# A change to a kernel

A Trainium2 kernel in Tile for eight cores. Each change is traced through the code before it is run; then its result is given, and at the end why.

## The inputs

From the reference program:

~~~python
kernel_name = 'mk_macaron_d1_jaxref_r4_a535d3'
~~~

The reference program's inputs, by name, type and shape, before any split over the cores:

~~~text
L0_attn_x: bfloat16 [1, 4096, 256]
L0_attn_WQ: bfloat16 [16, 16, 256]
L0_attn_WK: bfloat16 [16, 16, 256]
L0_attn_WV: bfloat16 [16, 16, 256]
L0_attn_WO: bfloat16 [16, 256, 16]
L0_ffn_W_exp: bfloat16 [256, 1024]
L0_ffn_b_exp: bfloat16 [1024]
L0_ffn_up_weights: bfloat16 [10, 512, 2, 2]
L0_ffn_up_bias: bfloat16 [1024]
L0_ffn_down_weights: bfloat16 [10, 512, 2, 2]
L0_ffn_W_con: bfloat16 [1024, 256]
L0_ffn_b_con: bfloat16 [256]
L0_ffn_down_bias: bfloat16 [256]
~~~

## The kernel

This version passes the check below.

~~~python
import numpy as np
import ml_dtypes
from concourse import mybir
import concourse.bass as bass
BF = mybir.dt.bfloat16
F32 = mybir.dt.float32
AF = mybir.ActivationFunctionType
ALU = mybir.AluOpType
SAFE = 57600.0
GROUP = [list(range(8))]
ALL8 = ("core_a", "core_b", "hbm")
EPS = 1e-5
def input_shard_spec():
    return {
        "L0_ffn_W_exp": (None, ALL8),
        "L0_ffn_b_exp": (ALL8,),
        "L0_ffn_up_bias": (ALL8,),
    }
def _bf(a):
    return np.ascontiguousarray(a).astype(ml_dtypes.bfloat16)
def _tables():
    p = np.arange(64)
    i = np.arange(128)
    rep = np.zeros((64, 14, 128), np.float32)
    for k in range(7):
        for ik in range(2):
            rep[:, 2 * k + ik, :] = ((p[:, None] >> k) == (i[None, :] >> (k + 1))) & (((i[None, :] >> k) & 1) == ik)
    msk = np.zeros((64, 128), np.float32)
    off = 0
    for k in range(7):
        s = 1 << k
        msk[:, off:off + s] = (p[:, None] & (s - 1)) == np.arange(s)[None, :]
        off += s
    fold = np.concatenate([rep.reshape(64, -1), msk], axis=1)
    ident = np.eye(128, dtype=np.float32)
    hmask = ((i[:, None] // 16) == np.arange(8)[None, :]).astype(np.float32)
    gen = np.concatenate([ident, hmask], axis=1)
    r = np.arange(128)
    causal = np.zeros((8, 128, 16), np.float32)
    sel = np.zeros((8, 128, 8), np.float32)
    for c in range(8):
        causal[c] = r[:, None] <= (16 * c + np.arange(16))[None, :]
        sel[c, :, c] = 1.0
    core = np.concatenate([causal, sel], axis=2)
    e16 = np.zeros((16, 8, 128), np.float32)
    for b in range(8):
        e16[b, b, :] = 1.0
        e16[8 + b, b, :] = 1.0
    past = np.zeros((8, 128, 8, 128), np.float32)
    p8, u16 = r // 16, r % 16
    for c in range(8):
        for t in range(8):
            past[c, :, t, :] = np.where((t < p8)[:, None] | ((t == p8)[:, None] & (r[None, :] <= (16 * c + u16)[:, None])), 0.0, -1e30)
    return _bf(fold), _bf(gen), _bf(core), _bf(e16.reshape(16, 1024)), _bf(past.reshape(8, 128, 1024))
def _zero_fill(eng, ap):
    eng.memset(ap, 0.0)
def kernel(tc, ins, outs):
    nc = tc.nc
    v, s, g, pe = nc.vector, nc.scalar, nc.gpsimd, nc.tensor
    ET = mybir.EngineType
    x = ins["L0_attn_x"]
    out = outs[0]
    t_fold, t_gen, t_core, t_e16, t_past = _tables()
    d_past = nc.inline_tensor(t_past, name="c_past")
    d_fold = nc.inline_tensor(t_fold, name="c_fold")
    d_gen = nc.inline_tensor(t_gen, name="c_gen")
    d_core = nc.inline_tensor(t_core, name="c_core")
    d_e16 = nc.inline_tensor(t_e16, name="c_esel")
    pid = nc.partition_id()
    with (
        tc.sbuf_pool(name="w", bufs=1) as wp,
        tc.sbuf_pool(name="a", bufs=2) as ap,
        tc.psum_pool(name="ps", bufs=2) as pp,
    ):
        def big():
            return pp.tile([128, 1536], F32, name="psS", tag="S", bufs=2)
        def misc(dt=F32, tag="m"):
            return pp.tile([128, 512 if dt == F32 else 1024], dt, name="psM", tag=tag, bufs=1)
        def bcast(dst, src, pat="R p f -> S p R f", **kw):
            return (dst, src, pat, kw)
        def gather(*items):
            with tc.collective(replica_groups=GROUP, shared_outs=[d[:] for d, _, _, _ in items], sems=len(items)) as cc:
                incs = [cc.remote_dma_broadcast_einops(d[:], sr, remote_sem=r, repeat=pat, **kw)
                        for r, (d, sr, pat, kw) in zip(cc.sems, items)]
                for r, inc, (d, _, _, _) in zip(cc.sems, incs, items):
                    cc.wait_inc(r, inc, acquire=[d[:]])
        wlo = wp.tile([64, 2, 7, 4], BF, name="wlo")
        for ud, nm in enumerate(("up", "down")):
            srcv = ins[f"L0_ffn_{nm}_weights"][0:7].rearrange("k (c p) a b -> c p k (a b)", c=8)
            nc.sync.dma_start(out=wlo[:, ud, :, :], in_=srcv[bass.ds(pid, 1)].rearrange("o p k e -> (o p) k e"))
        fold = wp.tile([64, 15 * 128], BF, name="fold", tag="r3")
        s.dma_start(out=fold[:], in_=d_fold[:, :])
        gen = wp.tile([128, 136], BF, name="gen")
        g.dma_start(out=gen[:], in_=d_gen[:, :])
        ident = gen[:, 0:128]
        hmask = gen[:, 128:136]
        wexp = wp.tile([128, 2, 128], BF, name="wexp")
        s.dma_start(out=wexp[:], in_=ins["L0_ffn_W_exp"][:, :].rearrange("(h p) i -> p h i", p=128))
        wexpT = wp.tile([128, 258], BF, name="wexpT")
        g.dma_start(out=wexpT[:, 256:257], in_=ins["L0_ffn_b_exp"][:].unsqueeze(1))
        whi = wp.tile([128, 2, 12, 4], BF, name="whi")
        for ud, nm in enumerate(("up", "down")):
            srcv = ins[f"L0_ffn_{nm}_weights"][7:10].rearrange("k (n p) a b -> p (k n) (a b)", p=128)
            g.dma_start(out=whi[:, ud, :, :], in_=srcv)
        core = wp.tile([128, 24], BF, name="core")
        nc.sync.dma_start(out=core[:], in_=d_core[bass.ds(pid, 1)].rearrange("o p f -> (o p) f"))
        causal = core[:, 0:16]
        sel = core[:, 16:24]
        xt = wp.tile([128, 4, 256], BF, name="xt")
        xv = x[0].rearrange("(i t c u) d -> i t c u d", i=4, t=8, c=8, u=16)
        for i in range(4):
            nc.sync.dma_start(out=xt[:, i, :], in_=xv[i, :, bass.ds(pid, 1), :, :])
        wcon = wp.tile([128, 8, 256], BF, name="wcon", tag="r0")
        g.dma_start(out=wcon[:], in_=ins["L0_ffn_W_con"][:, :].rearrange("(b p) n -> p b n", p=128))
        ub = wp.tile([128, 1], BF, name="ub")
        g.dma_start(out=ub[:], in_=ins["L0_ffn_up_bias"][:].unsqueeze(1))
        wqkv = wp.tile([128, 3, 2, 256], BF, name="wqkv", tag="r4")
        for j, nm in enumerate(("WQ", "WK", "WV")):
            nc.sync.dma_start(out=wqkv[:, j, :, :], in_=ins[f"L0_attn_{nm}"].rearrange("h k d -> (h k) d").rearrange("(m p) d -> p m d", p=128))
        brow = wp.tile([128, 256], BF, name="brow")
        v.memset(brow[:], 0.0)
        nc.sync.dma_start(out=brow[0:1, :], in_=ins["L0_ffn_b_con"][:].unsqueeze(0))
        nc.sync.dma_start(out=brow[1:2, :], in_=ins["L0_ffn_down_bias"][:].unsqueeze(0))
        esel = wp.tile([128, 1024], BF, name="esel")
        v.memset(esel[:], 0.0)
        nc.sync.dma_start(out=esel[0:16, :], in_=d_e16[:, :])
        wup = wp.tile([128, 8, 260], BF, name="wup")
        wdn = wp.tile([128, 8, 256], BF, name="wdn")
        bias16 = wp.tile([128, 128], BF, name="bias16")
        ones = wp.tile([128, 128], BF, name="ones")
        sq = [wp.tile([128, 4, 128], BF, name=f"sq{i}") for i in range(4)]
        nm = wp.tile([8, 4, 4], F32, name="nm")
        flag = wp.tile([128, 1], mybir.dt.int32, name="flag")
        expo = wp.tile([128, 4], F32, name="expo")
        hmf = wp.tile([128, 8], F32, name="hmf")
        wT = wp.tile([128, 3, 2, 256], BF, name="wT")
        woT = wp.tile([128, 2, 256], BF, name="woT")
        pdg = [wp.tile([128, 16, 128], BF, name=f"pdg{t}") for t in range(8)]
        x1 = [wp.tile([128, 256], F32, name=f"x1_{i}") for i in range(4)]
        x2 = [wp.tile([128, 256], F32, name=f"x2_{i}") for i in range(4)]
        qm = [wp.tile([128, 2, 8, 128], BF, name=f"qm{i}") for i in range(4)]
        kraw = [wp.tile([128, 8, 256], BF, name=f"kraw{i}") for i in range(4)]
        kall = [wp.tile([128, 2, 8, 128], BF, name=f"kall{i}") for i in range(4)]
        vall = [wp.tile([128, 8, 272], BF, name=f"vall{i}") for i in range(4)]
        xnT1 = [wp.tile([128, 2, 128], BF, name=f"xnT1_{i}") for i in range(4)]
        gT1 = [[wp.tile([128, 4, 128], BF, name=f"gT1_{i}_{q}") for q in range(2)] for i in range(4)]
        vl = [wp.tile([128, 16, 17], BF, name=f"vl{i}") for i in range(2)]
        def stats(src, mv):
            st = ap.tile([128, 6], F32, name="st", tag="st")
            v.bn_stats(st[:], src)
            v.bn_aggr(mv, st[:])
        def rstd_of(var, n):
            rs = ap.tile([128, n], F32, name="rs", tag="rs")
            ve = ap.tile([128, n], F32, name="ve", tag="ve")
            v.tensor_scalar(ve[:], var, EPS, None, op0=ALU.add)
            g.tensor_tensor(rs[:], ve[:], expo[:, 0:n], op=ALU.pow)
            return rs
        def norm(src, mean, rs):
            xn = ap.tile([128, 256], BF, name="xn", tag="xn")
            v.tensor_scalar(xn[:], src, mean, rs, op0=ALU.subtract, op1=ALU.mult)
            return xn
        def transp(xn, p):
            for h in range(2):
                pe.transpose(p[:, 128 * h:128 * (h + 1)], xn[:, 128 * h:128 * (h + 1)], ident)
        def two(p):
            return p[:, 0:256].rearrange("p (a b) -> p a b", a=2)
        def up_bias(ph, q):
            pe.matmul(ph[:, 0:512], lhsT=bias16[:], rhs=esel[:, 512 * q:512 * (q + 1)], start=True, stop=False, skip_group_check=True)
        def up_bank(xnT, ph, q, b0, b1, bias=True, first=True):
            for b in range(b0, b1):
                for h in range(2):
                    pe.matmul(ph[:, 128 * b:128 * (b + 1)], lhsT=wup[:, 4 * q + b, 128 * h:128 * (h + 1)], rhs=xnT[:, h, :],
                              start=(first and b == 0 and h == 0), stop=(not bias and b == 3 and h == 1), skip_group_check=True)
            if b1 == 4 and bias:
                pe.matmul(ph[:, 0:512], lhsT=bias16[:], rhs=esel[:, 512 * q:512 * (q + 1)], start=False, stop=True, skip_group_check=True)
        def down(gT, py, b0=0, b1=8):
            if b0 == 0:
                pe.matmul(py, lhsT=ones[:], rhs=brow[:], start=True, stop=False)
            for b in range(b0, b1):
                pe.matmul(py, lhsT=gT[b // 4][:, b % 4, :], rhs=wdn[:, b, :], start=False, stop=(b == 7))
        def warm(ps, n, k=128):
            for _ in range(n):
                pe.matmul(ps[:, 1024:1152], lhsT=ones[0:k, :], rhs=ones[0:k, :], start=True, stop=True, skip_group_check=True)
        def wide(ps, n):
            for _ in range(n):
                pe.matmul(ps[:, 1024:1536], lhsT=ones[:], rhs=esel[:, 0:512], start=True, stop=True, skip_group_check=True)
        with tc.manual_schedule(engines={ET.PE, ET.Activation, ET.DVE, ET.Pool}):
            s.preload_act_table(AF.Gelu)
            v.memset(ones[:], 1.0)
            idle = big()
            warm(idle, 30, 64)
            v.memset(bias16[:], 0.0)
            v.memset(expo[:], -0.5)
            for k in range(2):
                v.memset(vl[k][:, :, 16:17], 1.0)
            yT = wp.tile([128, 258], BF, name="yT")
            v.memset(yT[:, 257:258], 0.0)
            wul = wp.tile([128, 260], BF, name="wul")
            v.memset(wul[:, 258:260], 0.0)
            v.tensor_copy(hmf[:], hmask)
            pt = misc(BF)
            for h in range(2):
                pe.transpose(pt[:, 128 * h:128 * (h + 1)], wexp[:, h, :], ident)
            s.copy(wexpT[:, 0:256], pt[:, 0:256])
            mlo = [wp.tile([128, 128], BF, name=f"mlo{u}") for u in range(2)]
            mch = [wp.tile([128, 128], F32, name=f"mch{u}") for u in range(2)]
            mbase = 15 * 128 - 128
            def lowmat(u, fps, between=None):
                off = 0
                offs = []
                for k in range(7):
                    S = 1 << k
                    xk = wp.tile([64, S, 4], BF, name=f"xk{u}{k}")
                    v.tensor_tensor(xk[:], fold[:, mbase + S - 1:mbase + 2 * S - 1].unsqueeze(2).broadcast_to([64, S, 4]),
                                    wlo[:, u, k, :].unsqueeze(1).broadcast_to([64, S, 4]), op=ALU.mult)
                    xf = xk[:].rearrange("p b (e i) -> p (b e) i", i=2)
                    for ik in range(2):
                        pe.matmul(fps[:, off:off + 2 * S], lhsT=fold[:, (2 * k + ik) * 128:(2 * k + ik + 1) * 128],
                                  rhs=xf[:, :, ik], start=(ik == 0), stop=(ik == 1))
                    if k < 5:
                        warm(idle, 1, 64)
                    offs.append(off)
                    off += 2 * S
                if between:
                    between()
                cur, nxt = mch
                v.tensor_copy(cur[:, 0:2], fps[:, 0:2])
                for k in range(1, 7):
                    S = 1 << k
                    f = fps[:, offs[k]:offs[k] + 2 * S].rearrange("p (l e) -> p e l", e=2)
                    dst = (mlo[u] if k == 6 else nxt)[:, 0:2 * S].rearrange("p (e l) -> p e l", e=2)
                    v.tensor_tensor(dst, f, cur[:, 0:S].unsqueeze(1).broadcast_to([128, 2, S]), op=ALU.mult)
                    cur, nxt = nxt, cur
            lowmat(0, misc(tag="acc"))
            warm(idle, 24)
            h7 = whi[:, :, 0:4, :].rearrange("p u n (e i) -> p u n e i", e=2)
            h8 = whi[:, :, 4:8, :].rearrange("p u n (e i) -> p u n e i", e=2)
            h9 = whi[:, :, 8:12, :].rearrange("p u n (e i) -> p u n e i", e=2)
            chi = wp.tile([128, 2, 8, 8], F32, name="chi")
            c78 = wp.tile([128, 2, 8, 4], F32, name="c78")
            def chipath(u):
                for i9 in range(2):
                    for i8 in range(2):
                        c0 = 2 * i8 + 4 * i9
                        o = c78[:, u, c0:c0 + 2, :].rearrange("p i (b a) -> p i b a", b=2)
                        w7 = h7[:, u, i8 + 2 * i9, :, :].rearrange("p a i -> p i a").unsqueeze(2).broadcast_to([128, 2, 2, 2])
                        w8 = h8[:, u, 2 * i9:2 * i9 + 2, :, i8].rearrange("p a b -> p b a").unsqueeze(1).broadcast_to([128, 2, 2, 2])
                        g.tensor_tensor(o, w7, w8, op=ALU.mult)
                for i9 in range(2):
                    for j9 in range(2):
                        o = chi[:, u, 4 * i9:4 * i9 + 4, 4 * j9:4 * j9 + 4]
                        w9 = h9[:, u, :, j9, i9].unsqueeze(1).broadcast_to([128, 4, 4])
                        g.tensor_tensor(o, c78[:, u, 4 * i9:4 * i9 + 4, :], w9, op=ALU.mult)
            def wtrans(j, pq):
                for dh in range(2):
                    for m in range(2):
                        o = 512 * j + 256 * dh + 128 * m
                        pe.transpose(pq[:, o:o + 128], wqkv[:, j, m, 128 * dh:128 * (dh + 1)], ident)
            def wcopy(j, pq):
                s.copy(wT[:, j, :, :], pq[:, 512 * j:512 * (j + 1)].rearrange("p (a b) -> p a b", a=2))
            tmpc = wp.tile([128, 2, 8, 8], F32, name="tmpc")
            cown = wp.tile([128, 2, 8], F32, name="cown")
            selu = sel.unsqueeze(1).broadcast_to([128, 8, 8])
            def own(u):
                src = chi[:, u, :, :] if u == 0 else chi[:, u, :, :].rearrange("p a b -> p b a")
                v.tensor_tensor(tmpc[:, u, :, :], src, selu, op=ALU.mult)
                v.tensor_reduce(cown[:, u, :], tmpc[:, u, :, :], axis=mybir.AxisListType.X, op=ALU.add)
            chipath(0)
            for t in range(1, 5):
                _zero_fill(g, pdg[t][:, :, 0:16 * t])
            py = misc()
            pe.matmul(py[:, 0:257], lhsT=mlo[0][:], rhs=wexpT[:, 0:257], start=True, stop=True)
            warm(idle, 16)
            mv1 = wp.tile([128, 4, 2], F32, name="mv1")
            stats(xt[:, 0, :], mv1[:, 0, :])
            v.tensor_copy(yT[:, 0:257], py[:, 0:257])
            yall = wp.tile([128, 8, 258], BF, name="yall", tag="r1")
            cm = tc.collective(replica_groups=GROUP, shared_outs=[yall[:], wup[:], wdn[:]], sems=3)
            cc = cm.__enter__()
            def send(k, dst, src):
                inc = cc.remote_dma_broadcast_einops(dst[:], src, remote_sem=cc.sems[k], repeat="R p f -> S p R f")
                cc.wait_inc(cc.sems[k], inc, acquire=[dst[:]])
            send(0, yall, yT[:])
            own(0)
            diag = [wp.tile([128, 128], BF, name=f"diag{c}") for c in range(8)]
            for c in range(8):
                if c < 3:
                    v.tensor_scalar(diag[c][:], ident, cown[:, 0, c:c + 1], None, op0=ALU.mult)
                else:
                    s.activation(diag[c][:], ident, AF.Copy, scale=cown[:, 0, c:c + 1])
            chipath(1)
            _zero_fill(g, pdg[5][:, :, 0:80])
            rs1 = []
            bsum = wp.tile([128, 1], F32, name="bsum")
            zsb = wp.tile([128, 256], BF, name="zsb")
            dd = [wp.tile([128, n, 128], BF, name=f"diagd{k}", tag=f"og{k}") for k, n in enumerate((3, 5))]
            diag2 = [dd[0][:, c, :] if c < 3 else dd[1][:, c - 3, :] for c in range(8)]
            pu = misc()
            pbi = big()
            pz = []
            def between():
                own(1)
                for c in range(8):
                    if c < 3:
                        v.tensor_scalar(diag2[c], ident, cown[:, 1, c:c + 1], None, op0=ALU.mult)
                    else:
                        s.activation(diag2[c], ident, AF.Copy, scale=cown[:, 1, c:c + 1])
                stats(xt[:, 1, :], mv1[:, 1, :])
                rs1.append(rstd_of(mv1[:, 0:2, 1], 2))
                warm(idle, 6)
                for c in range(8):
                    pe.matmul(pbi[:, 0:1], lhsT=diag[c][:], rhs=yall[:, c, 256:257], start=(c == 0), stop=(c == 7))
                v.tensor_tensor(bsum[:], pbi[:, 0:1], ub[:], op=ALU.add)
                v.tensor_copy(wul[:, 256:257], bsum[:])
                v.tensor_tensor(wul[:, 257:258], bsum[:], wul[:, 256:257], op=ALU.subtract)
                for h in range(2):
                    for c in range(8):
                        pe.matmul(pu[:, 128 * h:128 * (h + 1)], lhsT=yall[:, c, 128 * h:128 * (h + 1)], rhs=diag[c][:], start=(c == 0), stop=(c == 7), skip_group_check=True)
                s.copy(wul[:, 0:256], pu[:, 0:256])
                send(1, wup, wul[:])
                pz.append(big())
                for c in range(8):
                    pe.matmul(pz[0][:, 0:256], lhsT=diag2[c], rhs=wcon[:, c, :], start=(c == 0), stop=(c == 7))
            lowmat(1, misc(tag="acc"), between)
            psl = pp.tile([128, 3072], BF, name="psL", tag="S", bufs=2)
            pwt = pp.tile([128, 3072], BF, name="psW", tag="S", bufs=2)
            wtrans(1, pwt)
            s.copy(zsb[:], pz[0][:, 0:256])
            wcopy(1, pwt)
            pd = misc(BF, tag="acc")
            pe.transpose(pd[:, 0:128], mlo[1][:], ident)
            mdT = wp.tile([128, 128], BF, name="mdT")
            v.tensor_copy(mdT[:], pd[:, 0:128])
            pw = misc()
            pe.matmul(pw[:, 0:256], lhsT=mdT[:], rhs=zsb[:], start=True, stop=True)
            wdl = wp.tile([128, 256], BF, name="wdl", tag="r6")
            s.copy(wdl[:], pw[:, 0:256])
            send(2, wdn, wdl[:])
            cm.__exit__(None, None, None)
            won = wp.tile([128, 2, 16, 16], BF, name="won", tag="r6")
            for m in range(2):
                nc.sync.dma_start(out=won[:, m, :, :], in_=ins["L0_attn_WO"][:, 128 * m:128 * (m + 1), :].rearrange("h p v -> p h v"))
            def ln1_norm(i):
                return norm(xt[:, i, :], mv1[:, i, 0:1], rs1[i // 2][:, i % 2:i % 2 + 1])
            def ln1_T(i, xn, p):
                transp(xn, p)
                v.tensor_copy(xnT1[i][:], two(p))
            ln1_T(0, ln1_norm(0), psl)
            for j in (2, 0):
                wtrans(j, pwt)
            for j in (2, 0):
                wcopy(j, pwt)
            bcol = wp.tile([128, 2, 8], BF, name="bcol")
            v.tensor_copy(bcol[:], wup[:, :, 256:258].rearrange("p b e -> p e b"))
            for t in range(6, 8):
                _zero_fill(g, pdg[t][:, :, 0:16 * t])
            def run(gen_, n=99):
                for _ in range(n):
                    if next(gen_, 0) == 0:
                        break
            def up_gelu(i):
                for q in range(2):
                    ph = big()
                    up_bank(xnT1[i], ph[:, 0:512], q, 0, 4)
                    s.activation(gT1[i][q][:], ph[:, 0:512].rearrange("p (a b) -> p a b", a=4), AF.Gelu)
                    yield
            pb = misc(BF)
            pe.transpose(pb[0:16, 0:128], bcol[:].rearrange("p e b -> p (e b)"), ident)
            v.tensor_copy(bias16[0:16, :], pb[0:16, 0:128])
            xn1 = ln1_norm(1)
            for i in (2, 3):
                stats(xt[:, i, :], mv1[:, i, :])
            rs1.append(rstd_of(mv1[:, 2:4, 1], 2))
            ug = [up_gelu(i) for i in range(4)]
            run(ug[0])
            ln1_T(1, xn1, misc(BF, "acc"))
            bfull = wp.tile([128, 8], F32, name="bfull")
            v.tensor_tensor(bfull[:], wup[:, :, 256], wup[:, :, 257], op=ALU.add)
            def qkv(i, tags=("m", "m"), hook=None):
                py = misc(tag=tags[0])
                for b in range(0, 6, 2):
                    down(gT1[i], py[:, 0:256], b, b + 2)
                    yield
                down(gT1[i], py[:, 0:256], 6, 8)
                v.scalar_tensor_tensor(x1[i][:], py[:, 0:256], 0.5, xt[:, i, :], op0=ALU.mult, op1=ALU.add)
                mv = ap.tile([128, 2], F32, name="mv", tag="mv")
                stats(x1[i][:], mv[:])
                rs = rstd_of(mv[:, 1:2], 1)
                if hook:
                    hook()
                xn = norm(x1[i][:], mv[:, 0:1], rs[:, 0:1])
                for _ in range(1 if i == 1 else 2):
                    yield
                p = misc(BF, tag=tags[1])
                transp(xn, p)
                xnT = ap.tile([128, 2, 128], BF, name="xnT2", tag="xnT2")
                v.tensor_copy(xnT[:], two(p))
                yield
                keep = []
                def squares():
                    g.tensor_tensor(sq[i][:, 0:2, :], keep[0][:], keep[0][:], op=ALU.mult)
                    g.tensor_tensor(sq[i][:, 2:4, :], kl[:].rearrange("p (a b) -> p a b", a=2), kl[:].rearrange("p (a b) -> p a b", a=2), op=ALU.mult)
                def qpart():
                    pq = misc(tag=tags[0])
                    for m in range(2):
                        for h in range(2):
                            pe.matmul(pq[:, 128 * m:128 * (m + 1)], lhsT=wT[:, 0, h, 128 * m:128 * (m + 1)], rhs=xnT[:, h, :], start=(h == 0), stop=(h == 1))
                    ql = ap.tile([128, 2, 128], BF, name="ql", tag="ql")
                    v.tensor_copy(ql[:], two(pq))
                    keep.append(ql)
                    for h in range(8):
                        if i == 0 and h < 2:
                            s.activation(qm[i][:, :, h, :], ql[:], AF.Copy, scale=hmf[:, h:h + 1])
                        else:
                            v.tensor_scalar(qm[i][:, :, h, :], ql[:], hmf[:, h:h + 1], None, op0=ALU.mult)
                        if i > 0 and h % 3 == 2:
                            yield
                if i > 0:
                    yield from qpart()
                    yield
                kl = ap.tile([128, 256], BF, name="kl", tag="kl")
                pk = misc(tag=tags[0])
                for m in range(2):
                    for h in range(2):
                        pe.matmul(pk[:, 128 * m:128 * (m + 1)], lhsT=wT[:, 1, h, 128 * m:128 * (m + 1)], rhs=xnT[:, h, :], start=(h == 0), stop=(h == 1))
                v.tensor_copy(kl[:], pk[:, 0:256])
                yield
                pv = misc(tag=tags[1])
                for h in range(2):
                    pe.matmul(pv[:, 0:256], lhsT=xnT[:, h, :], rhs=wT[:, 2, h, :], start=(h == 0), stop=(h == 1))
                vli = vl[i % 2]
                (s.copy if i == 0 else v.tensor_copy)(vli[:, :, 0:16], pv[:, 0:256].rearrange("p (a b) -> p a b", a=16))
                gather(bcast(kraw[i], kl[:]),
                       bcast(vall[i], vli[:].rearrange("p a b -> p (a b)"), "R (t u) f -> S (R u) t f", sizes=dict(t=8, u=16)))
                if i > 0:
                    squares()
                yield
                if i == 0:
                    for _ in qpart():
                        pass
                    squares()
            def place_k(i):
                for m in range(2):
                    v.tensor_copy(kall[i][:, m, :, :].rearrange("p t (r u) -> p t r u", r=8),
                                  kraw[i][:, :, 128 * m:128 * (m + 1)].rearrange("p r (t u) -> p t r u", t=8))
            def rest_T():
                p = misc(BF, "acc")
                for i in (2, 3):
                    for h in range(2):
                        pe.transpose(p[:, 256 * (i - 2) + 128 * h:256 * (i - 2) + 128 * (h + 1)], xn23[i - 2][:, 128 * h:128 * (h + 1)], ident)
                for i in (2, 3):
                    v.tensor_copy(xnT1[i][:], p[:, 256 * (i - 2):256 * (i - 1)].rearrange("p (a b) -> p a b", a=2))
            q0 = qkv(0, ("m", "acc"), rest_T)
            q1 = qkv(1)
            run(q0, 3)
            xn23 = [ln1_norm(i) for i in (2, 3)]
            run(q0, 1)
            run(ug[1])
            run(q0, 2)
            run(ug[2], 1)
            run(q0, 2)
            run(ug[2])
            run(q0)
            run(ug[3])
            s.preload_act_table(AF.Exp)
            place_k(0)
            run(q1, 4)
        def norms(i):
            pn = misc()
            pe.matmul(pn[0:8, 0:512], lhsT=hmask, rhs=sq[i][:].rearrange("p a b -> p (a b)"), start=True, stop=True)
            v.tensor_reduce(nm[:, i, :], pn[0:8, 0:512].rearrange("p (j f) -> p j f", j=4), axis=mybir.AxisListType.X, op=ALU.max)
            yield
        def verdict():
            nmx = wp.tile([8, 4], F32, name="nmx")
            v.tensor_reduce(nmx[:], nm[:].rearrange("p i j -> p j i"), axis=mybir.AxisListType.X, op=ALU.max)
            nall = wp.tile([8, 8, 4], F32, name="nall")
            gather(bcast(nall, nmx[:]))
            nch = wp.tile([8, 4], F32, name="nch")
            v.tensor_reduce(nch[:], nall[:].rearrange("p r j -> p j r"), axis=mybir.AxisListType.X, op=ALU.max)
            prod = wp.tile([8, 2], F32, name="prod")
            v.tensor_tensor(prod[:], nch[:, 0:2], nch[:, 2:4], op=ALU.mult)
            ok = wp.tile([8, 2], BF, name="ok")
            v.tensor_scalar(ok[:], prod[:], SAFE, None, op0=ALU.is_le)
            for _ in range(6):
                yield
            pn = misc()
            pe.matmul(pn[:, 0:2], lhsT=ones[0:8, :], rhs=ok[:], start=True, stop=True)
            cnt = wp.tile([128, 1], F32, name="cnt")
            v.tensor_reduce(cnt[:], pn[:, 0:2], axis=mybir.AxisListType.X, op=ALU.add)
            v.tensor_scalar(flag[:], cnt[:], 15.5, None, op0=ALU.is_lt)
            yield
        def wo_rows():
            pq = misc(BF)
            for hh in range(2):
                for m in range(2):
                    pe.transpose(pq[:, 256 * hh + 128 * m:256 * hh + 128 * (m + 1)], won[:, m, 8 * hh:8 * (hh + 1), :].rearrange("p a b -> p (a b)"), ident)
            v.tensor_copy(woT[:], pq[:, 0:512].rearrange("p (a b) -> p a b", a=2))
            yield
        def units_of(i):
            quads = [(T, qd) for T in range(8 * i) for qd in range(4)]
            full = []
            k = 0
            while k < len(quads):
                n = 2 if (len(quads) - k) in (2, 4) else 3
                full.append(("f", i, quads[k:k + n]))
                k += n
            q4 = lambda tt: [(tt, h, 4) for h in range(0, 16, 4)]
            d0, d1, d2 = q4(0), q4(1), q4(2)
            dg = [[(7, 0, 16), d0[0], d0[1]], [(6, 0, 16), d0[2], d0[3]], [(5, 0, 8), (5, 8, 8), d1[0]], [(4, 0, 8), (4, 8, 8), d1[1]],
                  [d1[2], d1[3], (3, 12, 4)], [(3, 0, 6), (3, 6, 6), d2[0]], [d2[1], d2[2], d2[3]]]
            return full + [("d", i, banks) for banks in dg]
        units = [u for i in range(4) for u in units_of(i)]
        last_of = {}
        first_of = {}
        for a, u in enumerate(units):
            last_of[u[1]] = a
            first_of.setdefault(u[1], a)
        def score(u):
            ps = big()
            i = u[1]
            if u[0] == "f":
                for b, (T, qd) in enumerate(u[2]):
                    m, j = qd // 2, qd % 2
                    pe.matmul(ps[:, 512 * b:512 * (b + 1)], lhsT=kall[T // 8][:, m, T % 8, :], rhs=qm[i][:, m, 4 * j:4 * j + 4, :], start=True, stop=True)
            else:
                for b, (tt, h0, nh) in enumerate(u[2]):
                    lo = 16 * tt
                    n = 128 - lo
                    for m in range(2):
                        ha, hb = max(h0, 8 * m), min(h0 + nh, 8 * m + 8)
                        if ha < hb:
                            pe.matmul(ps[:, 512 * b + (ha - h0) * n:512 * b + (hb - h0) * n], lhsT=kall[i][:, m, tt, :],
                                      rhs=qm[i][:, m, ha - 8 * m:hb - 8 * m, lo:128], start=True, stop=True, skip_group_check=True)
            return ps
        def expo_of(u, ps):
            i = u[1]
            if u[0] == "f":
                nb = len(u[2])
                pt = ap.tile([128, 12, 128], BF, name="pt", tag="pt", bufs=3)
                s.activation(pt[:, 0:4 * nb, :], ps[:, 0:512 * nb].rearrange("p (a b) -> p a b", b=128), AF.Exp, scale=0.25)
                return [(T, 4 * qd + a, pt[:, 4 * b + a, :]) for b, (T, qd) in enumerate(u[2]) for a in range(4)]
            items = []
            b = 0
            while b < len(u[2]):
                tt, h0, nh = u[2][b]
                c = 1
                while b + c < len(u[2]) and u[2][b + c][0] == tt and u[2][b + c][2] == nh:
                    c += 1
                lo = 16 * tt
                n = 128 - lo
                h1 = h0 + c * nh
                src = ps[:, 512 * b:512 * (b + c)].rearrange("p (c f) -> p c f", c=c)[:, :, 0:nh * n].rearrange("p c (a q) -> p c a q", q=n)
                s.activation(pdg[tt][:, h0:h1, lo:128].rearrange("p (c a) q -> p c a q", c=c), src, AF.Exp, scale=0.25)
                with tc.high_priority():
                    v.tensor_tensor(pdg[tt][:, h0:h1, lo:lo + 16], pdg[tt][:, h0:h1, lo:lo + 16],
                                    causal.unsqueeze(1).broadcast_to([128, h1 - h0, 16]), op=ALU.mult)
                items += [(8 * i + tt, h, pdg[tt][:, h, :]) for h in range(h0, h1)]
                b += c
            return items
        accs = {}
        def weigh(a, items):
            i = units[a][1]
            st = a == first_of[i]
            if st:
                accs[i] = misc(tag="acc")
            for k, (T, h, p) in enumerate(items):
                pe.matmul(accs[i][:, 17 * h:17 * h + 17], lhsT=p, rhs=vall[T // 8][:, T % 8, 17 * h:17 * h + 17],
                          start=(st and k == 0), stop=(a == last_of[i] and k == len(items) - 1), skip_group_check=True)
        def normalize(i):
            accv = accs[i][:, 0:272].rearrange("p (a b) -> p a b", a=16)
            rec = ap.tile([128, 16], F32, name="rec", tag="rec")
            v.reciprocal(rec[:], accv[:, :, 16])
            at = ap.tile([128, 16, 16], BF, name="at", tag="at")
            v.tensor_tensor(at[:], accv[:, :, 0:16], rec[:].unsqueeze(2).broadcast_to([128, 16, 16]), op=ALU.mult)
            return at
        hpre = [wp.tile([128, 1024], F32, name=f"hpre{i}", tag=f"r{i}") for i in range(3)]
        xnT3 = [wp.tile([128, 2, 128], BF, name=f"xnT3_{i}") for i in range(4)]
        def post(i, at):
            p = misc(BF)
            transp(at[:].rearrange("p a b -> p (a b)"), p)
            aT = ap.tile([128, 2, 128], BF, name="aT", tag="aT")
            v.tensor_copy(aT[:], two(p))
            yield
            po = misc()
            for h in range(2):
                pe.matmul(po[:, 0:256], lhsT=aT[:, h, :], rhs=woT[:, h, :], start=(h == 0), stop=(h == 1))
            v.tensor_tensor(x2[i][:], po[:, 0:256], x1[i][:], op=ALU.add)
            yield from second_half(i, i < 3)
        def second_half(i, spread):
            mv = ap.tile([128, 2], F32, name="mv", tag="mv")
            stats(x2[i][:], mv[:])
            rs = rstd_of(mv[:, 1:2], 1)
            xn = norm(x2[i][:], mv[:, 0:1], rs[:, 0:1])
            yield
            yield
            p = misc(BF)
            transp(xn, p)
            v.tensor_copy(xnT3[i][:], two(p))
            yield
            if spread:
                for q in range(2):
                    ph = misc()
                    for b in range(4):
                        up_bank(xnT3[i], ph[:, :], q, b, b + 1, False)
                        if b == 1:
                            yield
                    v.tensor_tensor(hpre[i][:, 512 * q:512 * (q + 1)].rearrange("p (b f) -> p b f", b=4), ph[:, :].rearrange("p (b f) -> p b f", b=4),
                                    bfull[:, 4 * q:4 * q + 4].unsqueeze(2).broadcast_to([128, 4, 128]), op=ALU.add)
                    yield
        og = [wp.tile([128, 8, 256], BF, name=f"og{i}", tag=f"og{i}") for i in range(4)]
        def attend_max(i, past):
            nb = 2 * (i + 1)
            at = ap.tile([128, 16, 16], BF, name="ats", tag="ats", bufs=1)
            for m in range(2):
                with tc.For_i(0, 8) as h:
                    def scores(kb):
                        c, t0 = kb // 2, 4 * (kb % 2)
                        ps = misc()
                        pe.matmul(ps[:, 0:512], lhsT=qm[i][:].rearrange("p m h q -> p (m h q)")[:, bass.ds(h * 128 + 1024 * m, 128)],
                                  rhs=kall[c][:, m, t0:t0 + 4, :], start=True, stop=True)
                        if c < i:
                            return ps[:, 0:512]
                        sm = wp.tile([128, 512], F32, name="sm", tag="r4")
                        v.tensor_tensor(sm[:], ps[:, 0:512], past[:, 128 * t0:128 * t0 + 512], op=ALU.add)
                        return sm[:]
                    mx = ap.tile([128, 8], F32, name="mx", tag="mx", bufs=1)
                    for kb in range(nb):
                        v.tensor_reduce(mx[:, kb:kb + 1], scores(kb), axis=mybir.AxisListType.X, op=ALU.max)
                    nmax = ap.tile([128, 2], F32, name="nmax", tag="nmax", bufs=1)
                    v.tensor_reduce(nmax[:, 0:1], mx[:, 0:nb], axis=mybir.AxisListType.X, op=ALU.max)
                    v.tensor_scalar(nmax[:, 1:2], nmax[:, 0:1], -0.25, None, op0=ALU.mult)
                    o = ap.tile([128, 17], F32, name="o", tag="o", bufs=1)
                    v.memset(o[:], 0.0)
                    for kb in range(nb):
                        c, t0 = kb // 2, 4 * (kb % 2)
                        pb_ = wp.tile([128, 512], BF, name="pb", tag="r5")
                        s.activation(pb_[:], scores(kb), AF.Exp, scale=0.25, bias=nmax[:, 1:2])
                        pT = misc(BF)
                        for t in range(4):
                            pe.transpose(pT[:, 128 * t:128 * (t + 1)], pb_[:, 128 * t:128 * (t + 1)], ident)
                        pk_ = ap.tile([128, 512], BF, name="pk", tag="pk", bufs=1)
                        v.tensor_copy(pk_[:], pT[:, 0:512])
                        po = misc()
                        for t in range(4):
                            pe.matmul(po[:, 0:17], lhsT=pk_[:, 128 * t:128 * (t + 1)],
                                      rhs=vall[c][:, t0 + t, bass.ds(h * 17 + 136 * m, 17)], start=(t == 0), stop=(t == 3))
                        v.tensor_tensor(o[:], po[:, 0:17], o[:], op=ALU.add)
                    rc = ap.tile([128, 1], F32, name="rc", tag="rc", bufs=1)
                    v.reciprocal(rc[:], o[:, 16:17])
                    v.tensor_scalar(at[:].rearrange("p a b -> p (a b)")[:, bass.ds(h * 16 + 128 * m, 16)], o[:, 0:16], rc[:, 0:1], None, op0=ALU.mult)
            p = misc(BF)
            transp(at[:].rearrange("p a b -> p (a b)"), p)
            aT = ap.tile([128, 2, 128], BF, name="aTs", tag="aTs", bufs=1)
            v.tensor_copy(aT[:], two(p))
            po = misc()
            for h in range(2):
                pe.matmul(po[:, 0:256], lhsT=aT[:, h, :], rhs=woT[:, h, :], start=(h == 0), stop=(h == 1))
            return po[:, 0:256]
        def with_max():
            past = wp.tile([128, 1024], BF, name="past", tag="r3")
            g.dma_start(out=past[:], in_=d_past[bass.ds(pid, 1)].rearrange("o p f -> (o p) f"))
            sends = []
            for i in range(4):
                v.tensor_tensor(x2[i][:], attend_max(i, past), x1[i][:], op=ALU.add)
                for _ in second_half(i, False):
                    pass
                for q in range(2):
                    ph = misc()
                    up_bank(xnT3[i], ph[:, :], q, 0, 4)
                    s.activation(gT1[i][q][:], ph[:, :].rearrange("p (a b) -> p a b", a=4), AF.Gelu)
                sends.append(emit(i, gT1[i]))
            gather(*sends)
            for i in range(4):
                store(g, i)
        def store(eng, i):
            eng.dma_start(out=out[0, 1024 * i:1024 * (i + 1), :].rearrange("(t q) d -> q t d", t=8), in_=og[i][:])
        def emit(i, gt, py=None):
            for r in emit_steps(i, gt, misc() if py is None else py, 8):
                pass
            return r
        def emit_steps(i, gt, py, n):
            for b in range(0, 8, n):
                down(gt, py[:, 0:256], b, b + n)
                if b + n < 8:
                    yield
            xo = ap.tile([128, 256], BF, name="xo", tag="xo", bufs=4)
            v.scalar_tensor_tensor(xo[:], py[:, 0:256], 0.5, x2[i][:], op0=ALU.mult, op1=ALU.add)
            yield bcast(og[i], xo[:], "R (t u) f -> S (R u) t f", sizes=dict(t=8, u=16))
        with tc.manual_schedule(engines={ET.PE, ET.Activation}):
            fill = [q1, qkv(2), qkv(3), wo_rows()]
            sc = {}
            placed = {0}
            def ensure(u):
                if u[0] == "d" and u[1] not in placed:
                    placed.add(u[1])
                    place_k(u[1])
            for a in range(2):
                ensure(units[a])
                sc[a] = score(units[a])
            prev = None
            for a, u in enumerate(units):
                items = expo_of(u, sc.pop(a))
                if a + 2 < len(units):
                    ensure(units[a + 2])
                    sc[a + 2] = score(units[a + 2])
                if prev is not None:
                    weigh(a - 1, prev)
                    if a - 1 == last_of[units[a - 1][1]]:
                        i = units[a - 1][1]
                        fill.append(post(i, normalize(i)))
                        if i == 1:
                            fill += [norms(j) for j in range(4)] + [verdict()]
                prev = items
                if u[0] == "f" or u[1] == 0:
                    while fill and next(fill[0], 0) == 0:
                        fill.pop(0)
            assert not fill
            idle = big()
            wide(idle, 3)
            weigh(len(units) - 1, prev)
            wide(idle, 3)
            p3 = post(3, normalize(3))
            for i in range(3):
                for q in range(2):
                    s.activation(gT1[i][q][:], hpre[i][:, 512 * q:512 * (q + 1)].rearrange("p (a b) -> p a b", a=4), AF.Gelu)
            next(p3)
            e0 = emit_steps(0, gT1[0], misc(tag="acc"), 4)
            next(e0)
            next(p3)
            sends = [next(e0)]
            sends.append(emit(1, gT1[1], idle))
            ph = big()
            for q in range(2):
                up_bias(ph[:, 512 * q:512 * (q + 1)], q)
            for _ in range(2):
                next(p3)
            e2 = emit_steps(2, gT1[2], misc(tag="acc"), 4)
            next(e2)
            for q in range(2):
                up_bank(xnT3[3], ph[:, 512 * q:512 * (q + 1)], q, 0, 4, False, False)
                s.activation(gT1[3][q][:], ph[:, 512 * q:512 * (q + 1)].rearrange("p (a b) -> p a b", a=4), AF.Gelu)
            sends.append(next(e2))
            e3 = emit_steps(3, gT1[3], misc(), 4)
            next(e3)
            sends.append(next(e3))
            gather(*sends)
        for i in range(4):
            store(nc.sync, i)
        big_scores = nc.values_load(flag[0:1, 0:1], min_val=0, max_val=1)
        with tc.If(big_scores > 0):
            with_max()
~~~

## The check

Each version is built for the chip and then run in the instruction-level simulator with its race detector on. The run must end, and the outputs must be finite and agree with the reference within bounds. A version can fail by a data race, a semaphore race, a deadlock, NaN or inf, wrong values, a read of memory that it has not written, or a refusal by the build. The simulator fills memory that was never written with NaN and refuses most reads of bytes that still belong to an earlier tile. Tile gives a tile its slot at its first write; tiles of one tag take their slots in the order in which the code first writes them, while other ready work may be reordered; a deadlock over slots is found when the kernel is built.

## Change 1, to the kernel above

~~~diff
--- before.py
+++ after.py
@@ -10,6 +10,11 @@
 GROUP = [list(range(8))]
 ALL8 = ("core_a", "core_b", "hbm")
 EPS = 1e-5
+A2, A1, A0 = -4.397398545334325, 12.565577226188042, -18.12401652014158
+LOG2C3 = -4.179934553807125
+LOG2E4 = 0.36067376022224085
+MAGIC = 12582912.0 + 256.0 + 127.0
+NSIDE = {2: 4, 3: 6}
 def input_shard_spec():
     return {
         "L0_ffn_W_exp": (None, ALL8),
@@ -380,7 +385,7 @@
                 py = misc(tag=tags[0])
                 for b in range(0, 6, 2):
                     down(gT1[i], py[:, 0:256], b, b + 2)
-                    yield
+                    yield "hold"
                 down(gT1[i], py[:, 0:256], 6, 8)
                 v.scalar_tensor_tensor(x1[i][:], py[:, 0:256], 0.5, xt[:, i, :], op0=ALU.mult, op1=ALU.add)
                 mv = ap.tile([128, 2], F32, name="mv", tag="mv")
@@ -496,8 +501,29 @@
                     pe.transpose(pq[:, 256 * hh + 128 * m:256 * hh + 128 * (m + 1)], won[:, m, 8 * hh:8 * (hh + 1), :].rearrange("p a b -> p (a b)"), ident)
             v.tensor_copy(woT[:], pq[:, 0:512].rearrange("p (a b) -> p a b", a=2))
             yield
+        side = {}
+        def side_exp(i, T, qd):
+            m, j = qd // 2, qd % 2
+            ps = misc()
+            pe.matmul(ps[:, 0:512], lhsT=kall[T // 8][:, m, T % 8, :], rhs=qm[i][:, m, 4 * j:4 * j + 4, :], start=True, stop=True)
+            yt = wp.tile([128, 2, 512], F32, name="se_yt", tag="og2")
+            y, t = yt[:, 0, :], yt[:, 1, :]
+            w = wp.tile([128, 512], F32, name="se_w", tag="og3")
+            pd = wp.tile([128, 4, 128], BF, name="pd", tag=f"og{len(side[i]) % 2}")
+            v.tensor_scalar(y, ps[:, 0:512], LOG2E4, LOG2C3, op0=ALU.mult, op1=ALU.add)
+            v.tensor_scalar(t, y, MAGIC, None, op0=ALU.add)
+            v.scalar_tensor_tensor(y, t, MAGIC, y, op0=ALU.subtract, op1=ALU.subtract)
+            ti = t.bitcast(mybir.dt.int32)
+            v.tensor_scalar(ti, ti, 23, None, op0=ALU.logical_shift_left)
+            v.scalar_tensor_tensor(w[:], y, A2, y, op0=ALU.add, op1=ALU.mult)
+            v.scalar_tensor_tensor(w[:], w[:], A1, y, op0=ALU.add, op1=ALU.mult)
+            v.scalar_tensor_tensor(pd[:].rearrange("p a b -> p (a b)"), w[:], A0, t, op0=ALU.add, op1=ALU.mult)
+            return [(T, 4 * qd + a, pd[:, a, :]) for a in range(4)]
         def units_of(i):
             quads = [(T, qd) for T in range(8 * i) for qd in range(4)]
+            ns = NSIDE.get(i, 0)
+            side[i] = [(i, T, qd) for T, qd in quads[len(quads) - ns:]]
+            quads = quads[:len(quads) - ns]
             full = []
             k = 0
             while k < len(quads):
@@ -558,14 +584,14 @@
                 b += c
             return items
         accs = {}
-        def weigh(a, items):
+        def weigh(a, items, ends=True):
             i = units[a][1]
             st = a == first_of[i]
             if st:
                 accs[i] = misc(tag="acc")
             for k, (T, h, p) in enumerate(items):
                 pe.matmul(accs[i][:, 17 * h:17 * h + 17], lhsT=p, rhs=vall[T // 8][:, T % 8, 17 * h:17 * h + 17],
-                          start=(st and k == 0), stop=(a == last_of[i] and k == len(items) - 1), skip_group_check=True)
+                          start=(st and k == 0), stop=(ends and a == last_of[i] and k == len(items) - 1), skip_group_check=True)
         def normalize(i):
             accv = accs[i][:, 0:272].rearrange("p (a b) -> p a b", a=16)
             rec = ap.tile([128, 16], F32, name="rec", tag="rec")
@@ -603,11 +629,11 @@
                     for b in range(4):
                         up_bank(xnT3[i], ph[:, :], q, b, b + 1, False)
                         if b == 1:
-                            yield
+                            yield "hold"
                     v.tensor_tensor(hpre[i][:, 512 * q:512 * (q + 1)].rearrange("p (b f) -> p b f", b=4), ph[:, :].rearrange("p (b f) -> p b f", b=4),
                                     bfull[:, 4 * q:4 * q + 4].unsqueeze(2).broadcast_to([128, 4, 128]), op=ALU.add)
                     yield
-        og = [wp.tile([128, 8, 256], BF, name=f"og{i}", tag=f"og{i}") for i in range(4)]
+        og = []
         def attend_max(i, past):
             nb = 2 * (i + 1)
             at = ap.tile([128, 16, 16], BF, name="ats", tag="ats", bufs=1)
@@ -698,6 +724,9 @@
                 ensure(units[a])
                 sc[a] = score(units[a])
             prev = None
+            held = []
+            free_at = 0
+            state = None
             for a, u in enumerate(units):
                 items = expo_of(u, sc.pop(a))
                 if a + 2 < len(units):
@@ -705,19 +734,29 @@
                     sc[a + 2] = score(units[a + 2])
                 if prev is not None:
                     weigh(a - 1, prev)
+                    if held and held[0][0] <= a:
+                        weigh(a - 1, held.pop(0)[1], False)
                     if a - 1 == last_of[units[a - 1][1]]:
                         i = units[a - 1][1]
                         fill.append(post(i, normalize(i)))
                         if i == 1:
                             fill += [norms(j) for j in range(4)] + [verdict()]
                 prev = items
-                if u[0] == "f" or u[1] == 0:
-                    while fill and next(fill[0], 0) == 0:
+                if u[0] == "f" and side[u[1]] and a >= free_at and a > first_of[u[1]] + 1 and state != "hold":
+                    held.append((a + 5, side_exp(*side[u[1]].pop(0))))
+                    free_at = a + 4
+                elif (u[0] == "f" or u[1] in (0, 2)):
+                    state = None
+                    while fill:
+                        state = next(fill[0], 0)
+                        if state != 0:
+                            break
                         fill.pop(0)
-            assert not fill
+            assert not fill and not held and not any(side.values()), (len(fill), held, side)
             idle = big()
             wide(idle, 3)
             weigh(len(units) - 1, prev)
+            og += [wp.tile([128, 8, 256], BF, name=f"og{i}", tag=f"og{i}") for i in range(4)]
             wide(idle, 3)
             p3 = post(3, normalize(3))
             for i in range(3):
~~~

### Trace

1. Diff, hunk by hunk.
 - Constants: `A2, A1, A0`, `LOG2C3`, `LOG2E4`, `MAGIC`, `NSIDE = {2: 4, 3: 6}`.
 - `qkv` and `second_half`: two bare yields become `yield "hold"`, while a `misc` tile of tag m is open.
 - `side_exp`: one PSUM tile of tag m, SBUF tiles on tags og2 (`se_yt`), og3 (`se_w`) and og0/og1 (`pd`), seven DVE instructions. `units_of` removes 4 or 6 quads from the ScalarE units.
 - `weigh` gets `ends`.
 - `og` becomes an empty list, filled after the loop.
 - Main loop: `held`, `free_at`, `state`; fill steps now also run in the diagonal units of i=2; the assert is wider.

2. Arithmetic. `y = s*LOG2E4 + LOG2C3`, where 0.36067 is 0.25·log2(e). 2^-4.18 is about 1/18.12. `MAGIC` is 12583295, between 2^23 and 2^24, so fp32 spacing is 1 and `t = y + MAGIC` rounds to MAGIC + n. `(t - MAGIC) - y` gives y = -f with |f| ≤ 0.5. The low nine bits of t's pattern are 383 + n = 256 + 127 + n; shifted left by 23 they form sign 1 and exponent 127 + n, so t becomes -2^n. Horner gives y³ + A2·y² + A1·y + A0, which at y = -f is -18.124·(1 + 0.6933f + 0.2426f² + 0.0552f³). Times -2^n this is 18.124·2^(n+f), i.e. exp(0.25 s). Signs and scale agree.

3. Does the exponent field wrap? `SAFE` = 57600 bounds |q·k| by 240, so the exponent is about ±87 plus the -4.18 shift: 127 + n stays near 36..210. Beyond that bound `flag` selects `with_max`, which recomputes everything from `qm`, `kall`, `vall`. Closed.

4. Operand legality. The first op has one PSUM input, the rest have SBUF inputs starting at partition 0, so no quadrant mismatch. Output to SBUF may be bf16. The shift is int32 in and out; the Trainium skill's DVE page states that logical shifts are exact on the 32-bit lane in raw-bit mode and immediates are raw there. In-place operands coincide element for element. `ti` is the same bytes of `yt`, so Tile sees t's write, the shift and the final read on one tile. No partial-overlap hazard.

5. Space. `se_yt` is 2·512·4 = 4096 bytes, `se_w` 2048, `pd` 1024; each og slot is already 8·256·2 = 4096. No growth.

6. Unit indices. i=0: 7 diagonal units, 0..6. i=1: 32 quads, ten threes and a two, 7..17, diagonal 18..24. i=2: 60 quads, twenty threes, 25..44, diagonal 45..51. i=3: 90 quads, thirty threes, 52..81, diagonal 82..88.

7. Will `assert not fill` hold? Yields left: q1 had 4 run, leaving 6; q2 11; q3 11; wo_rows 1; post(0) 8; post(1) 8; norms 4; verdict 7; post(2) 8. Total 64, plus one call to see post(2) end: 65. Steps: 7 + 11 + (20 - 4) + 7 + (30 - 6) = 65, exactly enough if every side unit finds a place and the list never runs dry early. post(2) is appended at a=52 after 41 steps, while 56 were then queued, so it does not.

8. Side slots by hand. Step 18 at a=17 is q3's first hold. a=25, 26: two more holds (a must exceed 26). a=27: state is hold, so step 21 closes `py`. a=28: side 1, held until 33, `free_at` 32. a=32, 36, 40: sides 2 to 4 (states None). a=44: step 34 is post(0)'s hold; diagonal units 45..51 do steps 35..41. a=52: step 42 hold, a=53: step 43. Sides for i=3: 54, 58, 62, 66, 70, 74. At a=55 step 44 is a hold, cleared at 56. post(2) starts at step 57 (a=72), holds at a=77 and 79, ends at step 65, a=81. The last held entry is popped at a=79. All three assertions hold with zero slack.

9. Can a side unit take tag m while a fill generator has it open? The m tiles crossing a yield are `py` in `qkv` and `ph` in `second_half`; both yields say "hold". `p`, `pq`, `pk`, `pv`, `po`, `pn` are read out before the following yield. The hold at a=17 crosses units 18..24, but those only use `big()` and acc, plus `place_k` and `normalize`. No slot cycle on PE: the side matmul waits only for a DVE read already emitted.

10. Accumulator. A held `weigh` at loop index a' uses units[a'-1]: for i=2, indices 32, 36, 40, 44; for i=3, 58, 62, 66, 70, 74, 78. None is first_of (25, 52), so `start` stays False and no new acc tile is made; none is last_of (51, 88), so the stopping matmul still comes last. Columns 17h are already written by the first units and have their bits set for accumulation: unit 25 covers twelve heads and unit 26 the rest, before index 32. Head `4*qd + a` and `T` match `expo_of`'s mapping.

11. Who writes the side operands? i=2: T=15, so `kall[1]`, placed by `ensure(units[18])` at a=16. i=3: T=22 and 23, so `kall[2]`, placed at a=43; `vall[2]` arrives through q2's gather. `qm[3]` is written at steps 24..26 (a=31..34), before unit 52 is scored at a=50. `wo_rows` (step 29) precedes post(0)'s use of `woT`. All are earlier writes.

12. Slot reuse of `pd`. `len(side[i]) % 2` after the pop alternates og1, og0. The next side is at least four units later on the other tag, and the same tag returns at eight, after the weigh at five. i=2's last, at a=40, uses og0 and is weighed at 45; i=3's first, at 54, uses og1. og2 and og3 are released by DVE instructions already emitted. `diag2` on og0/og1 has its last reader in the first block. No cycle.

13. `og` filled late: `emit_steps` and `store` read the same list object through the closure, and their first calls follow `og +=`. The final gather writes og0..og3 after every side tile's readers; `shared_outs` puts the slot claim in the collective, as a slot given at first write. Does a peer's broadcast reach og2 while a slower core still uses `se_yt`? The tiles are listed in `shared_outs` and acquired, and og0/og1 already had an earlier tenant, `dd`; how the ready signal is built is not printed. Moreover this gather needs every core's sends only for completion, so the protection rests on that claim.

14. Forecast. Nothing found fails. The riskiest new access is the side tile of tag m between fill steps, closed by `state != "hold"`; next is the exact 65-step budget, which closes. Residual risk lies in the builder's acceptance of `bitcast` and of the integer shift immediate, and in the collective's claim of og2/og3. A pass is expected.

Verdict before the run: it passes the check (chance of passing: 84 in 100).

### Result

The version passed the check.

## Why change 1 passed

A near version deadlocked:

~~~text
concourse.bass_interp.DeadlockException: Deadlock detected!
Tile psM_1491 (needed by I-1492, InstMatmult from kernel.py::508) is waiting for a slot of tag 'm' of pool 'ps' (bufs=1); all of that tag's slots are held by psM_1245.
If the tiles on a line above must be live at the same time, raise bufs= for their tag or give some of them another tag.
Core 0, ins I-1496, InstTensorScalarPtr from kernel.py::513 deadlocked waiting for instruction I-1492, InstMatmult from kernel.py::508 to complete in instruction I-1496
Core 0, ins I-1497, InstTensorScalarPtr from kernel.py::514 deadlocked waiting for instruction I-1496, InstTensorScalarPtr from kernel.py::513 to complete in instruction I-1497
[cut]
~~~

From that version to this one:

~~~diff
--- before.py
+++ after.py
@@ -386,5 +386,5 @@
                 for b in range(0, 6, 2):
                     down(gT1[i], py[:, 0:256], b, b + 2)
-                    yield
+                    yield "hold"
                 down(gT1[i], py[:, 0:256], 6, 8)
                 v.scalar_tensor_tensor(x1[i][:], py[:, 0:256], 0.5, xt[:, i, :], op0=ALU.mult, op1=ALU.add)
@@ -630,5 +630,5 @@
                         up_bank(xnT3[i], ph[:, :], q, b, b + 1, False)
                         if b == 1:
-                            yield
+                            yield "hold"
                     v.tensor_tensor(hpre[i][:, 512 * q:512 * (q + 1)].rearrange("p (b f) -> p b f", b=4), ph[:, :].rearrange("p (b f) -> p b f", b=4),
                                     bfull[:, 4 * q:4 * q + 4].unsqueeze(2).broadcast_to([128, 4, 128]), op=ALU.add)
@@ -727,4 +727,5 @@
             held = []
             free_at = 0
+            state = None
             for a, u in enumerate(units):
                 items = expo_of(u, sc.pop(a))
@@ -742,9 +743,13 @@
                             fill += [norms(j) for j in range(4)] + [verdict()]
                 prev = items
-                if u[0] == "f" and side[u[1]] and a >= free_at and a > first_of[u[1]] + 1:
+                if u[0] == "f" and side[u[1]] and a >= free_at and a > first_of[u[1]] + 1 and state != "hold":
                     held.append((a + 5, side_exp(*side[u[1]].pop(0))))
                     free_at = a + 4
                 elif (u[0] == "f" or u[1] in (0, 2)):
-                    while fill and next(fill[0], 0) == 0:
+                    state = None
+                    while fill:
+                        state = next(fill[0], 0)
+                        if state != 0:
+                            break
                         fill.pop(0)
             assert not fill and not held and not any(side.values()), (len(fill), held, side)
~~~

The weak place is tag m: `misc` gives it `bufs=1`, and PE runs in written order under `tc.manual_schedule(engines={ET.PE, ET.Activation})`. `side_exp` begins with `ps = misc()` and a PE matmul. If a fill generator is paused with its own m tile half accumulated, that matmul waits for a slot whose release needs PE matmuls written behind it.

The near version did this. Its message says `psM_1491` (needed by I-1492) waits for tag m, held by `psM_1245`. The holder's source line is not named, but the count gives it: the first side unit finds q3's `py` open. Recounted, q3's three pauses over `py` fall at a=17, 25 and 26. Without the state test the first side unit is taken at a=27, ahead of `down(gT1[i], py[:, 0:256], 6, 8)`.

In this version `yield "hold"` marks those pauses and `state != "hold"` sends a=27 to the fill branch. That closes `py` and copies it out; the first side unit runs at a=28. Before the change no side tile was put between two fill steps, so the bare `yield` was harmless. The deciding fact, that tag m's one slot is held by another tile when the side matmul needs it, is in the message; the order comes from the code.

On a chip. No chip run of this version is shown, and a pass in the simulator leaves that open.

The trace in hindsight. The forecast was right. Step 9 decided it, with step 8's trip count: q3's hold at a=26, `py` closed at a=27, first side unit at a=28. The 65 fill steps, the held indices and the cubic's coefficients recount correctly.

One false step: step 8, "All three assertions hold with zero slack". Only `fill` has none, ending at step 65 on a=81, the last full unit. `held` empties at a=79 and `side` at a=74, while the loop runs to a=88.

Step 13 leaned on an unprinted ready signal and on a guess that the gather needs the peers' sends only for completion. The pass settles, for the simulator, that og2 and og3 are claimed without a race, and that the build takes the `bitcast` and the integer shift.

To carry over. When new work on a one-slot PSUM tag is slipped between the steps of generators that PE issues in written order, list each pause at which a tile of that tag is still open and find the test that keeps the new work out there.
